# A change to a kernel

A Trainium2 kernel in raw Bass. Each change is traced through the code before it is run; then its result is given, and at the end why.

## The inputs

From the reference program:

~~~python
kernel_name = 'mk_audio_tower_d1_tok_audfeat1024_r4_a3ce44'
~~~

The reference program's inputs, by name, type and shape:

~~~text
x: float32 [64, 2, 4096]
L0_tok_W_embed: float32 [32, 2, 7]
L0_tok_b_embed: float32 [32]
L0_tok_W_proj: float32 [128, 512, 1]
L0_tok_b_proj: float32 [128]
L0_attn_W_in: float32 [256, 1024]
L0_attn_conv_w: float32 [512, 1, 4]
L0_attn_conv_b: float32 [512]
L0_attn_W_xproj: float32 [512, 33]
L0_attn_w_dt: float32 [512]
L0_attn_b_dt: float32 [512]
L0_attn_A_log: float32 [512, 16]
L0_attn_D_param: float32 [512]
L0_attn_W_out: float32 [512, 256]
L0_ffn_w_gate: float32 [256, 8]
L0_ffn_wi: float32 [8, 256, 512]
L0_ffn_wg: float32 [8, 256, 512]
L0_ffn_wo: float32 [8, 512, 256]
~~~

## The kernel

This version passes the check below. Parts that the changes do not touch are left out, as marked.

~~~python
from contextlib import ExitStack
import concourse.bass as bass
from concourse import mybir
ALU = mybir.AluOpType
ACT = mybir.ActivationFunctionType
AX_X = mybir.AxisListType.X
F32 = mybir.dt.float32
BF16 = mybir.dt.bfloat16
I32 = mybir.dt.int32
U32 = mybir.dt.uint32
P = 128
def audio_tower(nc, x, W_embed, b_embed, W_proj, b_proj, W_in, conv_w, conv_b, W_xproj, w_dt, b_dt, A_log,
                D_param, W_out, w_gate, wi, wg, wo, out):
    B, CI, L = x.shape
    CM, _, KW = W_embed.shape
    PAD = KW // 2
    T = W_proj.shape[0]
    DS = W_proj.shape[1] // CM
    C = L // DS
# ... lines 20 to 23 left out
    NK = C // P
    S = A_log.shape[1]
# ... lines 26 to 30 left out
    GB = 4
    GT = GB * T
# ... lines 33 to 35 left out
    EPS = 1e-5
    ROW = C + 2
    TOKENS = B * T
    REG = TOKENS + P
    NT = (2 * TOKENS - E) // P + E
    assert NT % 4 == 3
    MW = 2 * NK * H + NH * C
# ... lines 43 to 47 left out
    assert T == P and GT == 512 and C == 256 and NCH == 4 and G % 2 == 0 and S == 16 and H == 512
    rows_dram = nc.dram_tensor("expert_rows", [E * REG + P, ROW], F32).ap()
    ssm_dram = nc.dram_tensor("ssm_rows", [G, R, GT], F32).ap()
    h_dram = nc.dram_tensor("h_saved_rows", [G, P, GB * C], F32).ap()
    with ExitStack() as ctx:
        def sb(name, shape, dt=F32):
            return ctx.enter_context(nc.sbuf_tensor(name, shape, dt))
        def sem(name):
            return ctx.enter_context(nc.semaphore(name))
# ... lines 57 to 60 left out
        w_out_sb = sb("w_out_sb", [P, NCH, C])
        w_x = sb("w_x", [P, NCH, R])
        w_gate_sb = sb("w_gate_sb", [P, NK, E])
        diag_d = sb("diag_d", [P, NCH, P])
        diag_cw = sb("diag_cw", [P, NCH, TAPS, P])
        w_eff = sb("w_eff", [KX, T])
        a_neg = sb("a_neg", [P, NCH, S])
        cw = sb("cw", [P, NCH, TAPS])
        cb = sb("cb", [P, NCH])
        wdt = sb("wdt", [P, NCH])
        bdt = sb("bdt", [P, NCH])
        dpar = sb("dpar", [P, NCH])
# ... lines 73 to 79 stand in the diff
        SCN = NCH * GT
        arena = sb("arena", [P, E * MW])
        xc = [arena[:, i * SCN:(i + 1) * SCN].rearrange("p (c t) -> p c t", c=NCH) for i in range(2)]
        B_AT, C_AT, X_AT = 2 * SCN, 2 * SCN + S * GT, 2 * SCN + 2 * S * GT
        b_rep = arena[:, B_AT:B_AT + S * GT].rearrange("p (n t) -> p n t", n=S)
        c_rep = arena[:, C_AT:C_AT + S * GT].rearrange("p (n t) -> p n t", n=S)
        dBx = [arena[:, X_AT + i * SCN:X_AT + (i + 1) * SCN].rearrange("p (n t) -> p n t", n=QN) for i in range(2)]
        assert X_AT + 2 * SCN == E * MW
        w_moe = arena[:, :].rearrange("p (e m) -> p e m", e=E)
        delta = sb("delta", [P, NCH, GT])
        soft = sb("soft", [P, NCH, GT])
        u = sb("u", [P, NCH, GT])
        z = sb("z", [P, NCH, GT])
        yz = sb("yz", [P, NCH, GT])
        hc = [sb(f"hc{i}", [P, 2, GT]) for i in range(2)]
        XI = T + TAPS - 1
        xi = [sb(f"xi{i}", [P, GB, XI]) for i in range(2)]
        draw = sb("draw", [P, GT])
        ssm_sb = sb("ssm_sb", [R, GT])
        hnew = sb("hnew", [P, GB, C])
        hres = sb("hres", [P, GB, C])
        xw = sb("xw", [P, GB, NK, KX])
        xn = sb("xn", [P, GB, C])
        xnt = sb("xnt", [P, NK, GT])
        h2 = sb("h2", [P, GB, C])
        xt = [hres[0:KX, 2 * m:2 * m + 2, :].rearrange("p b c -> p (b c)") for m in range(2)]
        row = sb("row", [P, GB, ROW])
        xn2t = xn[:, :, :].rearrange("p (k b) c -> p k (b c)", k=NK)
        stat = sb("stat", [P, GB, 6])
        mv = sb("mv", [P, GB, 2])
        total = sb("total", [P, 2, GB])
        squares = sb("squares", [P, 2, GB])
        veps = sb("veps", [P, 2, GB])
        rstd = sb("rstd", [P, 2, GB])
        negm = sb("negm", [P, 2, GB])
# ... lines 115 to 117 left out
        einv = sb("einv", [P, GB])
# ... lines 119 to 122 left out
        slot = sb("slot", [P, 2, GB], U32)
        row2 = soft[:, :, :].rearrange("p c t -> p (c t)")[:, 0:GB * ROW].rearrange("p (b c) -> p b c", b=GB)
# ... lines 125 to 131 left out
        jlim = sb("jlim", [1, TOKENS // P])
        tile_no = sb("tile_no", [1, NT])
        cmp1 = z[0:1, 0, 0:E * (TOKENS // P)].rearrange("p (e j) -> p e j", e=E)
# ... lines 135 to 140 left out
        tab = sb("tab", [1, 2, NT + 4], I32)
        pad_at = sb("pad_at", [1, E], I32)
        pad_row = sb("pad_row", [P, ROW])
        XB = 4
        xg = [flat(delta[:, :, :])[:, i * ROW:(i + 1) * ROW] for i in range(XB)]
        xgt = [xnt[:, i, 0:C] for i in range(2)]
# ... lines 147 to 150 left out
        tok_id = [sb(f"tok_id{i}", [P, 1], U32) for i in range(XB)]
# ... lines 152 to 176 left out
        py = [psum[:, 4, 0:C], psum[:, 5, 0:C]]
# ... lines 178 to 183 left out
        s_const = sem("s_const")
        s_ctmp = sem("s_ctmp")
        s_zero = sem("s_zero")
        s_set = sem("s_set")
        s_diag = sem("s_diag")
        s_aexp = sem("s_aexp")
        s_wpt = sem("s_wpt")
        s_wptc = sem("s_wptc")
        s_weff = sem("s_weff")
        s_weffc = sem("s_weffc")
        x_loaded = sem("x_loaded")
        tx_full = sem("tx_full")
        tx_free = sem("tx_free")
        emb_full = sem("emb_full")
        emb_free = sem("emb_free")
        h_saved = sem("h_saved")
# ... lines 200 to 212 stand in the diff
        xnt_full = sem("xnt_full")
        xnt_free = sem("xnt_free")
        xi_full = sem("xi_full")
        xi_done = sem("xi_done")
        conv_full = sem("conv_full")
        conv_done = sem("conv_done")
        xc_ready = sem("xc_ready")
        xc_first = sem("xc_first")
        z_full = sem("z_full")
        z_free = sem("z_free")
# ... lines 223 to 250 left out
        row_ready = sem("row_ready")
        t_full = sem("t_full")
        xn2t_ready = sem("xn2t_ready")
        l_full = sem("l_full")
        lsub_ready = sem("lsub_ready")
        lexp_ready = sem("lexp_ready")
        second_exp = sem("second_exp")
        mask_ready = sem("mask_ready")
        n_full = sem("n_full")
        slot_ready = sem("slot_ready")
        scattered = sem("scattered")
        second_set = sem("second_set")
# ... lines 263 to 269 stand in the diff
        tab_ready = sem("tab_ready")
        pad_ready = sem("pad_ready")
        tile_loaded = [sem(f"tile_loaded{i}") for i in range(XB)]
        xg_turned = sem("xg_turned")
        xgt_ready = sem("xgt_ready")
        meta_ready = sem("meta_ready")
        gate_full = sem("gate_full")
        up_full = sem("up_full")
        silu_ready = sem("silu_ready")
        act_ready = sem("act_ready")
# ... lines 280 to 294 left out
        def steps(step, tail):
            for g in range(G):
                step(g, g % 2, g == 0, g < 2, g < G - 2, g == G - 1)
            tail(G - 1)
        def load_windows(eng, g, batches):
            for b in batches:
                def win(first_row, rows_, cut, width):
                    at0 = first_row * DS - PAD + cut
# ... lines 303 to 314 left out
        def _(sp):
# ... lines 316 to 344 left out
            def spread(dst, g, first, count):
                src = ssm_dram[bass.ds(g, 1), first:first + count, :]
                return sp.dma_start(dst, bass.AP(tensor=src.tensor, offset=src.offset, ap=[[0, P], [1, count * GT]]))
# ... lines 348 to 370 left out
            sp.wait_ge(s_set, 1)
            sp.dma_start(rows_dram[E * REG:E * REG + P, :], pad_row[:, :]).then_inc(padded, 16)
            def step(g, par, first, second, more, last):
                if not first:
# ... lines 375 to 377 left out
                if not first:
# ... lines 379 to 397 left out
            def tail(g):
# ... lines 399 to 401 left out
                free_for(C_AT + 2 * QN * GT, (hc_ready, NOWN * G - 4), (hc_pool, NPL * G))
# ... lines 403 to 405 left out
            steps(step, tail)
            sp.wait_ge(pad_ready, 1)
            for e in range(E):
                r = sp.value_load(pad_at[0:1, e:e + 1], min_val=0, max_val=E * REG)
                sp.dma_start(rows_dram[bass.ds(r, P), :], pad_row[:, :]).then_inc(padded, 16)
# ... lines 411 to 413 left out
            def load_tile(i, k, first):
                if not first:
# ... lines 416 to 418 left out
                sp.dma_start(xg[k], rows_dram[bass.ds(r, P), :]).then_inc(tile_loaded[k], 16)
# ... lines 420 to 429 left out
        def _(pool):
# ... lines 431 to 433 left out
            pool.affine_select(out=ident[:, :], in_=ident[:, :], compare_op=ALU.not_equal, fill=1.0, base=0,
                               pattern=[[-1, P]], channel_multiplier=1).then_inc(s_const, 1)
            pool.affine_select(out=below[:, :], in_=below[:, :], compare_op=ALU.is_gt, fill=0.0, base=0,
                               pattern=[[1, P]], channel_multiplier=-1).then_inc(s_const, 1)
# ... lines 438 to 442 left out
            pool.dma_start(w_x[:, :, :], W_xproj.rearrange("(c p) r -> p c r", p=P)).then_inc(s_wts, 16)
            pool.dma_start(w_out_sb[:, :, :], W_out.rearrange("(c p) n -> p c n", p=P)).then_inc(s_wts, 16)
            pool.dma_start(w_gate_sb[:, :, :], w_gate.rearrange("(k p) n -> p k n", p=P)).then_inc(s_wts, 16)
            pool.iota(key_w[:, :, :], pattern=[[0, GB], [-1, E]], base=E, channel_multiplier=0,
                      allow_small_or_imprecise_dtypes=True).then_inc(s_const, 1)
            pool.iota(ebase[:, :], pattern=[[REG, E]], base=0, channel_multiplier=0,
                      allow_small_or_imprecise_dtypes=True).then_inc(s_const, 1)
            pool.iota(jlim[:, :], pattern=[[P, TOKENS // P]], base=0, channel_multiplier=0,
                      allow_small_or_imprecise_dtypes=True).then_inc(s_const, 1)
            pool.iota(tile_no[:, :], pattern=[[1, NT]], base=0, channel_multiplier=0,
# ... lines 453 to 460 stand in the diff
                if c == (1 if g == 0 else 0):
                    pool.wait_ge(ln_ready, g + 1)
                pool.wait_ge(relu_ready, NCH * g + c + 1)
                pool.tensor_tensor(delta[:, c, :], delta[:, c, :], soft[:, c, :], ALU.add).then_inc(delta_ready, 1)
            def make_u(g, par, c):
                pool.wait_ge(delta_ready, NCH * g + c + 1)
                ahead(pool, dbx_ready, UN * (g - 1) + NQ * (c + 1))
                if c < 2:
                    ahead(pool, sum_done, HU * (g - 1) + nth_sum[21] + 1)
                pool.tensor_tensor(u[:, c, :], delta[:, c, :], xc[par][:, c, :], ALU.mult).then_inc(u_ready, 1)
            def make_dbx(g, k):
                c, q = k // NQ, k % NQ
                if q == 0:
                    pool.wait_ge(u_ready, NCH * g + c + 1)
                if c == 0:
                    pool.wait_ge(b_loaded[q], 16 * (g + 1))
                ahead(pool, scan_done, HU * g + 2 * k - 2)
                if g == 0 and k == 0:
                    two = u[:, 0, :].rearrange("p (a t) -> p a t", a=1).broadcast_to([P, 2, GT])
                    pool.tensor_tensor(dBx[0][:, 0:2, :], two, b_rep[:, 0:2, :], ALU.mult).then_inc(dbx_first, 1)
                    pool.tensor_tensor(dBx[0][:, 2:4, :], two, b_rep[:, 2:4, :], ALU.mult).then_inc(dbx_ready, 1)
# ... lines 482 to 496 stand in the diff
                pool.tensor_tensor(row[:, :, C + 1:C + 2], einv[:, :].rearrange("p (b a) -> p b a", a=1),
                                   esecond[:, :].rearrange("p (b a) -> p b a", a=1), ALU.mult).then_inc(second_set, 1)
            def times_c(g, k):
                pool.wait_ge(scan_done, HU * g + k + 1)
                j = k % HC
                if k < HC:
                    pool.wait_ge(c_loaded[j // 2], 16 * (g + 1))
                pool.tensor_tensor(ON_POOL[k], ON_POOL[k], flat(c_rep[:, 2 * j:2 * j + 2, :]), ALU.mult).then_inc(hc_pool, 1)
# ... lines 505 to 510 stand in the diff
                        in_=row[:, b, :], in_offset=None).then_inc(scattered, 16)
            def step(g, par, first, second, more, last):
                add_delta(g, 0)
# ... lines 514 to 545 stand in the diff
                pool.wait_ge(slot_ready, g + 1)
                for k, src in ((0, row2), (1, row)):
                    for b in range(GB):
                        pool.indirect_dma_start(
# ... lines 550 to 562 stand in the diff
                pool.wait_ge(y_ready, i + 1)
                if not first:
                    pool.wait_ge(added, 16 * i)
                pool.sem_inc(passed, 1)
                pool.indirect_dma_start(
                    out=out.rearrange("b o l -> (b o) l"),
                    out_offset=bass.IndirectOffsetOnAxis(ap=tok_id[k][:, 0:1], axis=0), in_=yt[k % 2],
                    in_offset=None, bounds_check=TOKENS - 1, oob_is_err=False, compute_op=ALU.add).then_inc(added, 16)
            for k in range(XB):
                add_tile(k, k, k == 0)
# ... lines 573 to 578 left out
        def _(actq):
# ... lines 580 to 585 left out
            actq.activation(wpt.rearrange("p j t -> p (j t)"), bank_a, ACT.Copy).then_inc(s_wptc, 1)
            actq.wait_ge(s_weff, 1)
            actq.activation(w_eff[:, :], bank_b[0:KX, 0:T], ACT.Copy).then_inc(s_weffc, 1)
            def evac_xt(g, m):
# ... lines 590 to 593 left out
                nc.scalar.activation(xt[m], bank_a[0:KX, :], ACT.Copy).then_inc(tx_free, 1)
            def evac_h(g, m):
# ... lines 596 to 599 left out
                for b in (2 * m, 2 * m + 1):
                    last = nc.scalar.activation(hnew[:, b, :], bank_a[:, (b % 2) * C:(b % 2 + 1) * C], ACT.Identity,
                                                accum_out=total[:, 0, b:b + 1])
                last.then_inc(emb_free, 1)
            def centre(g):
                actq.wait_ge(emb_free, 2 * g + 2)
                nc.scalar.activation(negm[:, 0, :], total[:, 0, :], ACT.Copy, scale=-1.0 / C).then_inc(centred, 1)
            def square(g, part):
                if part == 0:
                    actq.wait_ge(centred, g + 1)
                    ahead(actq, xnt_full, NK * g)
                    ahead(actq, sum_done, HU * (g - 2) + nth_sum[26] + 1)
                    ahead(actq, l_full, g - 2)
                for b in (2 * part, 2 * part + 1):
# ... lines 614 to 620 stand in the diff
                    actq.wait_ge(xnt_full, NK * min(g + 3, G))
                    actq.wait_ge(sum_done, HU * g + nth_sum[26] + 1)
                    ahead(actq, l_full, g)
                for b in (2 * part, 2 * part + 1):
                    last = nc.scalar.activation(xn[:, b, :], h2[:, b, :], ACT.Identity, accum_out=total[:, 1, b:b + 1])
                last.then_inc(summed2, 1)
            def square2(g, part):
                pair = slice(2 * part, 2 * part + 2)
                actq.wait_ge(summed2, 2 * g + part + 1)
                nc.scalar.activation(negm[:, 1, pair], total[:, 1, pair], ACT.Copy, scale=-1.0 / C).then_inc(centred2, 1)
                actq.wait_ge(centred2, 2 * g + part + 1)
                for b in (2 * part, 2 * part + 1):
# ... lines 633 to 658 stand in the diff
                    ahead(actq, xnt_full, NK * g)
                    ahead(actq, sum_done, HU * (g - 2) + nth_sum[26] + 1)
                    ahead(actq, l_full, g - 2)
                for b in (2 * part, 2 * part + 1):
                    last = nc.scalar.activation(xn[:, b, :], hnew[:, b, :], ACT.Identity, scale=rstd[:, 0, b:b + 1],
                                                bias=shift[:, 0, b:b + 1])
                if part == 1:
                    last.then_inc(xn_ready, 1)
            def evac_xnt(g, k):
                actq.wait_ge(xnt_full, NK * g + k + 1)
                nc.scalar.activation(xnt[:, k, :], bank_a, ACT.Copy).then_inc(xnt_free, 1)
            def evac_xi(g, c, bank=bank_a):
                actq.wait_ge(xi_full, NCH * g + c + 1)
                ahead(actq, conv_full, NCH * g + c - 1)
                nc.scalar.activation(xi[c % 2][:, :, TAPS - 1:XI], bank.rearrange("p (b t) -> p b t", b=GB), ACT.Copy)\
                    .then_inc(xi_done, 1)
            def evac_conv(g, par, c, bank=bank_a):
# ... lines 676 to 679 left out
                nc.scalar.activation(xc[par][:, c, :], bank, ACT.Identity, bias=cb[:, c:c + 1]).then_inc(conv_done, 1)
            def conv_silu_first(c, bank):
                actq.wait_ge(conv_full, c + 1)
                done = xc_ready if c >= NCH - 2 else xc_first
                nc.scalar.activation(xc[0][:, c, :], bank, ACT.Silu, bias=cb[:, c:c + 1]).then_inc(conv_done, 1)
                actq.wait_ge(conv_done, c + 1)
                actq.sem_inc(done, 1)
                if c == NCH - 1:
                    load_exp_and_ln()
            def evac_ssm_first():
                actq.wait_ge(ssm_full, 1)
                nc.scalar.activation(ssm_sb[:, :], ssm_bank[0:R, :], ACT.Copy).then_inc(ssm_done, 1)
            def softplus_first():
                actq.wait_ge(draw_loaded, 16)
                nc.scalar.activation(soft[:, 0, :], draw[:, :], ACT.Abs, scale=wdt[:, 0:1], bias=bdt[:, 0:1])\
                    .then_inc(abs_first, 1)
                actq.wait_ge(abs_first, 1)
                nc.scalar.activation(soft[:, 0, :], soft[:, 0, :], ACT.Exp, scale=-1.0).then_inc(sexp_first, 1)
                actq.wait_ge(sexp_first, 1)
                nc.scalar.activation(soft[:, 0, :], soft[:, 0, :], ACT.Ln, bias=1.0).then_inc(ln_first, 1)
                softplus_relu(0, 0)
                evac_z(0, 0)
                for c in range(1, NCH):
                    nc.scalar.activation(soft[:, c, :], draw[:, :], ACT.Abs, scale=wdt[:, c:c + 1],
                                         bias=bdt[:, c:c + 1]).then_inc(abs_ready, 1)
            def softplus_exp_rest():
                actq.wait_ge(abs_ready, NCH - 1)
                nc.scalar.activation(soft[:, 1:, :], soft[:, 1:, :], ACT.Exp, scale=-1.0).then_inc(sexp_ready, 1)
            def softplus_ln_rest():
                actq.wait_ge(sexp_ready, 1)
                nc.scalar.activation(soft[:, 1:, :], soft[:, 1:, :], ACT.Ln, bias=1.0).then_inc(ln_ready, 1)
            def silu_x(g, par):
# ... lines 712 to 714 left out
                nc.scalar.activation(xc[par][:, NCH - 1, :], bank_a, ACT.Silu, bias=cb[:, NCH - 1:NCH])\
                    .then_inc(xc_ready, 1)
                load_exp_and_ln()
            def evac_ssm(g):
                actq.wait_ge(ssm_full, g + 1)
                ahead(actq, ssm_stored, 16 * g)
                nc.scalar.activation(ssm_sb[:, :], bank_a[0:R, :], ACT.Copy).then_inc(ssm_done, 1)
            def softplus_abs(g, c):
# ... lines 723 to 725 left out
                nc.scalar.activation(soft[:, c, :], draw[:, :], ACT.Abs, scale=wdt[:, c:c + 1], bias=bdt[:, c:c + 1])\
                    .then_inc(abs_ready, 1)
            def softplus_exp(g):
                actq.wait_ge(abs_ready, NCH * (g + 1) - 1)
                nc.scalar.activation(soft[:, :, :], soft[:, :, :], ACT.Exp, scale=-1.0).then_inc(sexp_ready, 1)
            def softplus_ln(g):
                actq.wait_ge(sexp_ready, g + 1)
                nc.scalar.activation(soft[:, :, :], soft[:, :, :], ACT.Ln, bias=1.0).then_inc(ln_ready, 1)
            def softplus_relu(g, c):
                ahead(actq, u_ready, NCH * (g - 1) + c + 1)
                ahead(actq, dA_ready, HU * (g - 1) + HC * (c + 1))
                nc.scalar.activation(delta[:, c, :], draw[:, :], ACT.Relu, scale=wdt[:, c:c + 1], bias=bdt[:, c:c + 1])\
                    .then_inc(relu_ready, 1)
            def evac_z(g, c):
                actq.wait_ge(z_full, NCH * g + c + 1)
                ahead(actq, gate_done, NCH * (g - 1) + c + 1)
                nc.scalar.activation(z[:, c, :], bank_a, ACT.Copy).then_inc(z_free, 1)
# ... lines 743 to 745 left out
            def exps(g, k):
# ... lines 747 to 756 left out
                nc.scalar.activation(dst.rearrange("p i (b t) -> p (i b) t", b=GB)[:, :, 0:1],
                                     zeros[:, :].rearrange("p (b a) -> p b a", a=1), ACT.Copy)
                for i in range(2):
# ... lines 760 to 762 left out
                    last = nc.scalar.activation(o, d, ACT.Exp, scale=a_neg[:, c, n:n + 1])
                last.then_inc(dA_ready, 1)
            def norm2(g, part):
                if part == 0:
                    actq.wait_ge(pow2, g + 1)
                    ahead(actq, scattered, 16 * 2 * GB * g)
                for b in (2 * part, 2 * part + 1):
                    last = nc.scalar.activation(row[:, b, 0:C], h2[:, b, :], ACT.Identity, scale=rstd[:, 1, b:b + 1],
                                                bias=shift[:, 1, b:b + 1])
                if part == 1:
                    last.then_inc(row_ready, 1)
            def evac_xn2t(g, k):
# ... lines 775 to 780 stand in the diff
                for b in range(GB):
                    last = nc.scalar.activation(row2[:, b, 0:C], h2[:, b, :], ACT.Identity, scale=rstd[:, 1, b:b + 1],
                                                bias=shift[:, 1, b:b + 1])
                last.then_inc(row_ready, 1)
            def copy_rows(g):
                actq.wait_ge(row_ready, g + 1)
                actq.wait_ge(scattered, 16 * 2 * GB * g)
                nc.scalar.activation(row[:, :, 0:C], row2[:, :, 0:C], ACT.Copy).then_inc(row_copied, 1)
            def router_exp(g):
                actq.wait_ge(lsub_ready, g + 1)
                nc.scalar.activation(r_ex, r_sub, ACT.Exp).then_inc(lexp_ready, 1)
            def second_gate(g):
# ... lines 793 to 798 stand in the diff
                for m in range(2):
                    evac_h(0, m)
# ... lines 801 to 810 stand in the diff
                    evac_xnt(0, k)
                evac_xi(0, 0, emb_pair[0])
                for c in range(NCH):
                    if c + 1 < NCH:
                        evac_xi(0, c + 1, emb_pair[(c + 1) % 2])
                    conv_silu_first(c, emb_pair[c % 2])
                evac_ssm_first()
                for m in range(2):
                    evac_xt(1, m)
                for m in range(2):
# ... lines 821 to 825 left out
            def step(g, par, first, second, more, last):
                for k in range(HU):
# ... lines 828 to 831 left out
                    if first and k == 3:
                        softplus_ln_rest()
                    if first and k in (3, 4, 5):
                        softplus_relu(0, k - 2)
                    if first and k == 0:
                        evac_z(0, 2)
                    if k == 1 and not first:
                        evac_z(g, 2)
                    if k == 2:
                        evac_z(g, 3)
# ... lines 842 to 848 stand in the diff
                        if k in (5, 6):
                            evac_xnt(g + 1, k - 5)
                        if k in (7, 14, 17):
                            evac_xi(g + 1, (7, 10, 14, 17).index(k))
                        if k in (10, 13, 16):
                            evac_conv(g + 1, 1 - par, (10, 13, 16).index(k), bank_a if k == 10 else bank_b)
                    if k == 10:
                        silu_z(g)
                        if not last:
                            evac_xi(g + 1, 1)
                        load_exp_and_ln()
                    if not first:
                        if k == 4:
                            softplus_relu(g, 2)
                            softplus_relu(g, 3)
                        if k in (6, 8):
                            sum2(g - 1, (k - 6) // 2)
# ... lines 866 to 872 stand in the diff
                            evac_xn2t(g - 1, (k - 20) // 2)
                        if k == 25:
                            router_exp(g - 1)
                        if k == 30:
                            second_gate(g - 1)
                    if not last:
                        if k == 19:
                            silu_x(g + 1, 1 - par)
                        if k == 21:
                            evac_ssm(g + 1)
# ... lines 883 to 887 left out
                    if not last:
                        if k in (24, 25, 27):
                            softplus_abs(g + 1, {24: 0, 25: 2, 27: 3}[k])
                        if k == 24:
                            softplus_abs(g + 1, 1)
                        if k == 27:
                            softplus_exp(g + 1)
                        if k == 28:
                            softplus_ln(g + 1)
                        if k == 29:
                            softplus_relu(g + 1, 0)
# ... lines 899 to 911 stand in the diff
                router_exp(g)
                copy_rows(g)
                second_gate(g)
            actq.wait_ge(s_zero, 2)
            front()
            actq.wait_ge(s_diag, N_DIAG + 1)
            exps(0, 0)
            softplus_exp_rest()
            evac_z(0, 1)
            steps(step, tail)
            def evac_x(i, k):
# ... lines 923 to 925 left out
                nc.scalar.activation(xgt[k % 2], px[:, 0:C], ACT.Copy).then_inc(xgt_ready, 1)
# ... lines 927 to 931 left out
            def weigh(i, k):
# ... lines 933 to 936 left out
                nc.scalar.activation(yt[k % 2], py[k % 2], ACT.Copy, scale=tok_w[k][:, 0:1]).then_inc(y_ready, 1)
            def tiles(i, first, last):
                number = 3 if last else XB
                for k in range(number):
# ... lines 941 to 943 left out
                    if not (first and k == 0):
# ... lines 945 to 952 left out
        def _(dve):
            dve.memset(band, 0.0).then_inc(s_band0, 1)
            dve.memset(e_last, 0.0).then_inc(s_band0, 1)
            dve.wait_ge(s_band0, 2)
            dve.memset(e_last[:, KX - 1:KX], 1.0)
            dve.memset(xw[:, :, :, :], 0.0).then_inc(s_band0, 1)
            dve.wait_ge(s_band0, 3)
            dve.memset(xw[:, :, :, KX - 1:KX], 1.0).then_inc(s_zero, 1)
            for i in range(2):
                dve.memset(xi[i][:, :, 0:TAPS - 1], 0.0)
            dve.memset(zeros[:, :], 0.0)
# ... lines 964 to 970 stand in the diff
                    last = nc.vector.bn_stats(stat[:, b, :], h2[:, b, :])
                last.then_inc(last_stats, 1)
                dve.wait_ge(last_stats, 1)
# ... lines 974 to 981 stand in the diff
                    dve.wait_ge(dbx_first, 1)
                elif k % 2 == 0 or (g == 0 and k == 1):
                    dve.wait_ge(dbx_ready, UN * g + k // 2 + 1)
                h = flat(dA[k % 2])
                src = flat(dBx[(k // 2) % 2][:, 2 * (k % 2):2 * (k % 2) + 2, :])
                if k in ON_POOL:
                    state_free(g, k)
                    out_ = ON_POOL[k]
                else:
                    out_ = h
                nc.vector.tensor_tensor_scan(out_, h, src, 0.0, ALU.mult, ALU.add).then_inc(scan_done, 1)
            def state_free(g, k):
# ... lines 994 to 1005 left out
                if k == 23:
                    ahead(dve, row_ready, g)
# ... lines 1008 to 1011 left out
            def times_c(g, k):
# ... lines 1013 to 1022 left out
                nc.vector.tensor_tensor(flat(hc[n % 2][:, :, :]), flat(dA[k % 2]), flat(c_rep[:, 2 * j:2 * j + 2, :]),
                                        ALU.mult).then_inc(hc_ready, 1)
            def gate_y(g, c):
# ... lines 1026 to 1029 left out
                nc.vector.tensor_tensor(yz[:, c, :], yacc[c % 2], z[:, c, :], ALU.mult).then_inc(gate_done, 1)
            def residual(g, m, bank=bank_b):
                dve.wait_ge(o_full, 2 * g + m + 1)
                if m == 0:
                    dve.wait_ge(hres_loaded, 16 * (g + 1))
                    ahead(dve, h2_stored, 16 * g)
                    ahead(dve, row_ready, g)
                dst = h2[:, 2 * m:2 * m + 2, :].rearrange("p b c -> p (b c)")
                src = hres[:, 2 * m:2 * m + 2, :].rearrange("p b c -> p (b c)")
                nc.vector.tensor_tensor(dst, bank, src, ALU.add).then_inc(h2_ready, 1)
# ... lines 1040 to 1051 left out
            def first_keys(g):
                dve.wait_ge(lexp_ready, g + 1)
                nc.vector.scalar_tensor_tensor(out=r_key, in0=r_sub, scalar=0.0, in1=key_w[:, :, :],
                                               op0=ALU.is_ge, op1=ALU.mult).then_inc(dv, 1)
# ... lines 1056 to 1058 left out
            def one_hot(g, n, k, done):
                after(g, n)
                nc.vector.tensor_tensor(oh[:, k, :, :], r_key, bc(kmax[:, :]), ALU.is_equal).then_inc(done, 1)
            def without_first(g):
                after(g, 4)
                nc.vector.scalar_tensor_tensor(out=r_rest, in0=oh[:, 0, :, :], scalar=-1.0e30, in1=r_sub,
                                               op0=ALU.mult, op1=ALU.add).then_inc(dv, 1)
            def exp_sum(g):
                nc.vector.tensor_reduce(esum[:, :], r_ex, AX_X, ALU.add).then_inc(dv, 1)
# ... lines 1068 to 1071 left out
            def exp_inverse(g):
                after(g, 6)
                ahead(dve, second_set, g)
                nc.vector.reciprocal(einv[:, :], esum[:, :]).then_inc(dv, 1)
# ... lines 1076 to 1078 left out
            def second_keys(g):
                after(g, 9)
                nc.vector.tensor_tensor(r_key, r_eq, key_w[:, :, :], ALU.mult).then_inc(dv, 1)
            def positions(g):
# ... lines 1083 to 1085 left out
                nc.vector.tensor_tensor(r_pos, earlier, cb_, ALU.add).then_inc(dv, 1)
            def new_counts(g):
                after(g, 12)
                nc.vector.tensor_tensor(counts[:, :], bank_b[:, GB * E:(GB + 1) * E], counts[:, :], ALU.add)\
                    .then_inc(dv, 1)
            def chosen_positions(g):
                after(g, 13)
                both = bank_b[:, 7 * GB * E:8 * GB * E].rearrange("p (k n) -> p k n", k=1).broadcast_to([P, 2, GB * E])
                nc.vector.tensor_tensor(r_at.rearrange("p k b e -> p k (b e)"), both,
                                        oh[:, :, :, :].rearrange("p k b e -> p k (b e)"), ALU.mult).then_inc(dv, 1)
            def slots(g):
                after(g, 14)
                nc.vector.tensor_reduce(r_slot, r_at, AX_X, ALU.add).then_inc(dv, 1)
            def slots_out(g):
                after(g, 15)
                nc.vector.tensor_copy(slot[:, :, :], r_slot).then_inc(slot_ready, 1)
            def front():
                dve.wait_ge(s_const, 9)
                dve.tensor_copy(counts[:, :], ebase[:, :]).then_inc(s_diag, 1)
                dve.wait_ge(s_par, 16 * N_PAR)
                for c in range(NCH):
                    for k in range(TAPS):
                        dve.tensor_scalar(diag_cw[:, c, k, :], ident[:, :], cw[:, c, k:k + 1], None, ALU.mult)\
                            .then_inc(s_diag, 1)
                dve.wait_ge(s_aexp, 1)
                dve.tensor_scalar(a_neg[:, :, :], a_neg[:, :, :], -1.0, None, ALU.mult)
                for c in range(NCH):
                    dve.tensor_scalar(diag_d[:, c, :], ident[:, :], dpar[:, c:c + 1], None, ALU.mult).then_inc(s_diag, 1)
                dve.wait_ge(s_diag, N_DIAG + 1)
            def step(g, par, first, second, more, last):
                for k in range(HU):
                    scan(g, k)
                    if k == 1 and not first:
# ... lines 1119 to 1126 left out
                    if not first:
# ... lines 1128 to 1145 left out
                    if not first:
# ... lines 1147 to 1193 left out
            steps(step, tail)
            base = ROUTER * G
            dve.wait_ge(slot_ready, G)
# ... lines 1197 to 1199 left out
            J = TOKENS // P
# ... lines 1201 to 1204 left out
            nc.vector.tensor_reduce(nt[:, :], cmp1, AX_X, ALU.add).then_inc(dv, 1)
            dve.wait_ge(dv, base + 3)
            nc.vector.tensor_tensor_scan(tend[:, :], ones_e[:, :], nt[:, :], 0.0, ALU.mult, ALU.add).then_inc(dv, 1)
# ... lines 1208 to 1213 left out
            nc.vector.tensor_reduce(e_of, cmp2, AX_X, ALU.add).then_inc(dv, 1)
            nc.vector.tensor_tensor(cmp3, cmp2, nt_b, ALU.mult).then_inc(dv, 1)
            dve.wait_ge(dv, base + 7)
            nc.vector.tensor_reduce(t_of, cmp3, AX_X, ALU.add).then_inc(dv, 1)
            dve.wait_ge(dv, base + 8)
            nc.vector.tensor_tensor(r_of, tile_no[:, :], t_of, ALU.subtract).then_inc(dv, 1)
            nc.vector.tensor_scalar(b_of, e_of, float(REG), None, ALU.mult).then_inc(dv, 1)
            dve.wait_ge(dv, base + 10)
            nc.vector.scalar_tensor_tensor(out=r_of, in0=r_of, scalar=float(P), in1=b_of,
                                           op0=ALU.mult, op1=ALU.add).then_inc(dv, 1)
            dve.wait_ge(dv, base + 11)
            nc.vector.tensor_scalar(tab[:, 1, 0:NT], r_of, float(E * REG), None, ALU.min).then_inc(dv, 1)
            nc.vector.tensor_scalar(tab[:, 0, 0:NT], e_of, float(E - 1), None, ALU.min).then_inc(dv, 1)
            dve.wait_ge(dv, base + 13)
            dve.sem_inc(tab_ready, 1)
            def meta(i, k):
# ... lines 1230 to 1236 stand in the diff
                dve.wait_ge(up_full, i + 1)
                if not (isinstance(i, int) and i < 2):
                    dve.wait_ge(at_full, i - 1)
                nc.vector.tensor_tensor(act[k % 2], pu[k % 2], sg[k % 2], ALU.mult).then_inc(act_ready, 1)
            def evac_at(i, k):
                dve.wait_ge(at_full, i + 1)
                if not (isinstance(i, int) and i < 2):
                    dve.wait_ge(y_full, i - 1)
                nc.vector.tensor_copy(actt[k % 2], pt).then_inc(actt_ready, 1)
            def tiles(i, first, last):
                number = 3 if last else XB
                for k in range(number):
                    if not (first and k == 0):
# ... lines 1250 to 1258 left out
        def _(pe):
            pe.wait_ge(s_emb, 16 * N_EMB)
            pe.wait_ge(s_const, 1)
# ... lines 1262 to 1366 left out
            def project_out(g, m, b):
                if m == 0 and b == 0:
                    pe.wait_ge(gate_done, NCH * (g + 1))
                    ahead(pe, slot_ready, g)
# ... lines 1371 to 1373 left out
                for c in range(NCH):
                    last = nc.tensor.matmul(bank_b[:, b * C:(b + 1) * C], yz[:, c, t0:t0 + T], w_out_sb[:, c, :],
# ... lines 1376 to 1378 left out
            def project_out_last(g, m, chunks):
# ... lines 1380 to 1385 left out
                for b in range(2):
                    t0 = (2 * m + b) * T
                    for c in chunks:
                        last = nc.tensor.matmul(bank[:, b * C:(b + 1) * C], yz[:, c, t0:t0 + T], w_out_sb[:, c, :],
# ... lines 1390 to 1392 left out
            def turn_row(g, k, src=row):
                if k == 0:
                    pe.wait_ge(row_ready, g + 1)
# ... lines 1396 to 1445 left out
            def step(g, par, first, second, more, last):
                for k in range(HU):
                    if k in (0, 1) and not (first and k == 0):
                        project_z(g, 2 + k, 0)
                    if k in (2, 3, 5, 6) and not first:
# ... lines 1451 to 1464 left out
                    if not first:
# ... lines 1466 to 1484 left out
            def tail(g):
                for m in range(2):
                    project_out_last(g, m, (NCH - 1,))
                pe.wait_ge(slot_ready, g)
                turn_row(g, 0, row2)
                turn_row(g, 1, row2)
# ... lines 1491 to 1494 left out
            steps(step, tail)
            pe.wait_ge(tab_ready, 1)
            pe.wait_ge(w_loaded, 16 * 3 * E)
            def turn_tile(i, k):
# ... lines 1499 to 1501 left out
                for q in range(NK):
                    last = nc.tensor.transpose(px[:, q * P:(q + 1) * P], xg[k][:, q * P:(q + 1) * P], ident[:, :])
                last.then_inc(xg_turned, 1)
            def hidden(i, k, e, base, dst, done):
# ... lines 1506 to 1509 left out
                last.then_inc(done, 1)
# ... lines 1511 to 1517 left out
            def down(i, k, e):
# ... lines 1519 to 1521 left out
                for q in range(NH):
                    w = w_moe[:, bass.ds(e, 1), 2 * NK * H + q * C:2 * NK * H + (q + 1) * C]\
# ... lines 1524 to 1529 left out
            def tiles(i, first, last):
                number = 3 if last else XB
                e = None
                for k in range(number):
                    t = i + k
                    e_before = expert(t - 1) if k == 0 and not first else e if k else None
# ... lines 1536 to 1542 left out
                    if not (first and k == 0):
                        turn_act(t - 1, (k - 1) % XB)
                    hidden(t, k, e, NK * H, pu, up_full)
                    if not (first and k == 0):
# ... lines 1547 to 1574 left out
~~~

## The check

Each version is built for the chip and then run in the instruction-level simulator with its race detector on. The run must end, and the outputs must be finite and agree with the reference within bounds. A version can fail by a data race, a semaphore race, a deadlock, NaN or inf, wrong values, a read of memory that it has not written, or a refusal by the build. The simulator fills memory that was never written with NaN and refuses most reads of bytes that still belong to an earlier tile. The race detector takes semaphore waits and drains, with what follows from them, as order. Queue order serves between TensorE's matmuls and transposes, except in the row-tile case below; on another engine it does not order a compute instruction's write after an earlier compute instruction's read, whatever the distance. It also counts as data races, when nothing orders them, two engines on one PSUM bank and 32-partition quadrant, reads included; two matmuls from different row tiles of one tiling mode into one bank and quadrant; and two Pool instructions in which different Q7 cores both read or both write the same 16 partitions, the cores being counted from each operand's start partition. A wait on an engine's compute instruction covers its earlier compute instructions. Most reads of SBUF or PSUM bytes last written under another tensor's name are refused, padding included.

## Change 1, to the kernel above

~~~diff
--- before.py
+++ after.py
@@ -73,7 +73,7 @@
         below = sb("below", [P, P], BF16)
         ones_bf = sb("ones_bf", [P, P], BF16)
         key_w = sb("key_w", [P, GB, E])
-        eps = sb("eps", [P, 1])
+        half = sb("half", [P, GB])
         zeros = sb("zeros", [P, 2 * GB])
         counts = sb("counts", [P, E])
         tokf = sb("tokf", [P, GB])
@@ -200,13 +200,13 @@
         hres_loaded = sem("hres_loaded")
         last_stats = sem("last_stats")
         last_means = sem("last_means")
-        last_ready = sem("last_ready")
         centred = sem("centred")
         summed2 = sem("summed2")
         centred2 = sem("centred2")
         stat1 = sem("stat1")
         stat2 = sem("stat2")
-        pow_step = [sem(f"pow_step{i}") for i in range(2)]
+        squared = [sem(f"squared{i}") for i in range(2)]
+        root_ready = [sem(f"root_ready{i}") for i in range(2)]
         pow1 = sem("pow1")
         pow2 = sem("pow2")
         xn_ready = sem("xn_ready")
@@ -263,7 +263,6 @@
         row_copied = sem("row_copied")
         last_set = sem("last_set")
         first_set = sem("first_set")
-        tok_step = sem("tok_step")
         dv = sem("dv")
         padded = sem("padded")
         w_loaded = sem("w_loaded")
@@ -453,8 +452,11 @@
                       allow_small_or_imprecise_dtypes=True).then_inc(s_const, 1)
             pool.iota(tokf[:, :], pattern=[[P, GB]], base=0, channel_multiplier=1,
                       allow_small_or_imprecise_dtypes=True).then_inc(s_const, 1)
-            pool.memset(eps[:, :], EPS).then_inc(s_const, 1)
+            pool.memset(half[:, :], -0.5).then_inc(s_const, 1)
             pool.memset(ones_bf[:, :], 1.0).then_inc(s_const, 1)
+            def inverse_root(g, which, ready):
+                pool.wait_ge(ready, g + 1)
+                pool.tensor_tensor(rstd[:, which, :], veps[:, which, :], half[:, :], ALU.pow).then_inc(root_ready[which], 1)
             def add_delta(g, c):
                 if g == 0 and c == 0:
                     pool.wait_ge(ln_first, 1)
@@ -482,15 +484,6 @@
                     return
                 rep = u[:, c, :].rearrange("p (a t) -> p a t", a=1).broadcast_to([P, QN, GT])
                 pool.tensor_tensor(dBx[k % 2], rep, b_rep[:, q * QN:(q + 1) * QN, :], ALU.mult).then_inc(dbx_ready, 1)
-            def first_row(g):
-                pool.wait_ge(slot_ready, g + 1)
-                pool.wait_ge(row_ready, g + 1)
-                pool.tensor_copy(row[:, :, C:C + 1].bitcast(I32), tokf[:, :].rearrange("p (b a) -> p b a", a=1))\
-                    .then_inc(tok_step, 1)
-                pool.tensor_copy(row[:, :, C + 1:C + 2], einv[:, :].rearrange("p (b a) -> p b a", a=1))\
-                    .then_inc(first_set, 1)
-                pool.wait_ge(tok_step, g + 1)
-                pool.tensor_scalar(tokf[:, :], tokf[:, :], float(GT), 1.0, ALU.add, ALU.mult)
             def second_row(g):
                 pool.wait_ge(scattered, 16 * (2 * GB * g + GB))
                 pool.wait_ge(second_exp, g + 1)
@@ -505,6 +498,7 @@
             def scatter(g, k, b0):
                 if b0 == 0:
                     pool.wait_ge((first_set, second_set)[k], g + 1)
+                    pool.wait_ge(slot_ready, g + 1)
                 for b in (b0, b0 + 1):
                     pool.indirect_dma_start(
                         out=rows_dram[:, :], out_offset=bass.IndirectOffsetOnAxis(ap=slot[:, k, b:b + 1], axis=0),
@@ -514,32 +508,34 @@
                 make_u(g, par, 0)
                 for k in range(UN):
                     make_dbx(g, k)
+                    if k == 1 and not last:
+                        inverse_root(g + 1, 0, stat1)
                     if k in (3 if first else 0, 6, 11):
                         c = {0: 1, 3: 1, 6: 2, 11: 3}[k]
                         add_delta(g, c)
                         make_u(g, par, c)
                     if not second:
-                        if k == 2:
-                            first_row(g - 2)
                         if k in (2, 3):
                             scatter(g - 2, 0, 2 * (k - 2))
                         if k == 4:
                             second_row(g - 2)
                         if k in (4, 5):
                             scatter(g - 2, 1, 2 * (k - 4))
+                    if k == 7 and not first:
+                        inverse_root(g - 1, 1, stat2)
                     if k in (8, 9, 10, 12, 13, 14):
                         times_c(g, {8: 12, 9: 15, 10: 18, 12: 21, 13: 23, 14: 26}[k])
             def scatter_last(g):
                 pool.wait_ge(row_ready, g + 1)
                 pool.wait_ge(mask_ready, g + 1)
                 weight = einv[:, :].rearrange("p (b a) -> p b a", a=1)
-                pool.tensor_copy(row2[:, :, C:C + 1].bitcast(I32), tokf[:, :].rearrange("p (b a) -> p b a", a=1))\
-                    .then_inc(last_set, 1)
+                pool.tensor_scalar(row2[:, :, C:C + 1], tokf[:, :].rearrange("p (b a) -> p b a", a=1), float(g * GT), 1.0,
+                                   ALU.add, ALU.mult).then_inc(last_set, 1)
                 pool.tensor_copy(row2[:, :, C + 1:C + 2], weight).then_inc(last_set, 1)
                 pool.wait_ge(row_copied, 1)
                 pool.wait_ge(second_exp, g + 1)
-                pool.tensor_copy(row[:, :, C:C + 1].bitcast(I32), tokf[:, :].rearrange("p (b a) -> p b a", a=1))\
-                    .then_inc(last_set, 1)
+                pool.tensor_scalar(row[:, :, C:C + 1], tokf[:, :].rearrange("p (b a) -> p b a", a=1), float(g * GT), 1.0,
+                                   ALU.add, ALU.mult).then_inc(last_set, 1)
                 pool.tensor_tensor(row[:, :, C + 1:C + 2], weight, esecond[:, :].rearrange("p (b a) -> p b a", a=1),
                                    ALU.mult).then_inc(last_set, 1)
                 pool.wait_ge(last_set, 4)
@@ -550,13 +546,15 @@
                             out=rows_dram[:, :], out_offset=bass.IndirectOffsetOnAxis(ap=slot[:, k, b:b + 1], axis=0),
                             in_=src[:, b, :], in_offset=None).then_inc(scattered, 16)
             def tail(g):
-                first_row(g - 1)
                 scatter(g - 1, 0, 0)
                 scatter(g - 1, 0, 2)
+                inverse_root(g, 1, stat2)
                 second_row(g - 1)
                 scatter(g - 1, 1, 0)
                 scatter(g - 1, 1, 2)
                 scatter_last(g)
+            pool.wait_ge(s_const, 9)
+            inverse_root(0, 0, stat1)
             steps(step, tail)
             pool.wait_ge(h2_stored, 16 * G)
             def add_tile(i, k, first):
@@ -614,7 +612,12 @@
                     last = nc.scalar.activation(xn[:, b, :], hnew[:, b, :], ACT.Square, bias=negm[:, 0, b:b + 1],
                                                 accum_out=squares[:, 0, b:b + 1])
                 if part == 1:
-                    last.then_inc(stat1, 1)
+                    last.then_inc(squared[0], 1)
+                    variance(g, 0, stat1)
+            def variance(g, which, ready):
+                actq.wait_ge(squared[which], g + 1)
+                nc.scalar.activation(veps[:, which, :], squares[:, which, :], ACT.Copy, scale=1.0 / C, bias=EPS)\
+                    .then_inc(ready, 1)
             def sum2(g, part):
                 actq.wait_ge(h2_ready, 2 * g + part + 1)
                 if part == 0:
@@ -633,26 +636,14 @@
                     last = nc.scalar.activation(xn[:, b, :], h2[:, b, :], ACT.Square, bias=negm[:, 1, b:b + 1],
                                                 accum_out=squares[:, 1, b:b + 1])
                 if part == 1:
-                    last.then_inc(stat2, 1)
-            def root(g, which, spread_of, scale, done):
-                step = pow_step[which]
-                nc.scalar.activation(veps[:, which, :], spread_of, ACT.Ln, scale=scale, bias=eps[:, 0:1]).then_inc(step, 1)
-                actq.wait_ge(step, 2 * g + 1)
-                nc.scalar.activation(rstd[:, which, :], veps[:, which, :], ACT.Exp, scale=-0.5).then_inc(step, 1)
-                actq.wait_ge(step, 2 * g + 2)
+                    last.then_inc(squared[1], 1)
+                    variance(g, 1, stat2)
+            def shifts(g, which, done):
+                actq.wait_ge(root_ready[which], g + 1)
                 for b in range(GB):
                     last = nc.scalar.activation(shift[:, which, b:b + 1], negm[:, which, b:b + 1], ACT.Copy,
                                                 scale=rstd[:, which, b:b + 1])
                 last.then_inc(done, 1)
-            def root1(g):
-                actq.wait_ge(stat1, g + 1)
-                root(g, 0, squares[:, 0, :], 1.0 / C, pow1)
-            def root2(g):
-                actq.wait_ge(stat2, g + 1)
-                root(g, 1, squares[:, 1, :], 1.0 / C, pow2)
-            def root2_last(g):
-                actq.wait_ge(last_ready, 1)
-                root(g, 1, mv[:, :, 1], 1.0, pow2)
             def norm1(g, part):
                 if part == 0:
                     actq.wait_ge(pow1, g + 1)
@@ -775,6 +766,11 @@
                 actq.wait_ge(t_full, NK * g + k + 1)
                 actq.wait_ge(sum_done, HU * g + nth_sum[26] + 1)
                 nc.scalar.activation(xn2t[:, k, :], bank_b, ACT.Copy).then_inc(xn2t_ready, 1)
+            def shifts_last(g):
+                actq.wait_ge(last_means, 1)
+                nc.scalar.activation(negm[:, 1, :], mv[:, :, 0], ACT.Copy, scale=-1.0)
+                nc.scalar.activation(veps[:, 1, :], mv[:, :, 1], ACT.Copy, bias=EPS).then_inc(stat2, 1)
+                shifts(g, 1, pow2)
             def norm2_last(g):
                 actq.wait_ge(pow2, g + 1)
                 actq.wait_ge(delta_ready, NCH * (g + 1))
@@ -793,6 +789,12 @@
                 actq.wait_ge(dv, ROUTER * g + 7)
                 ahead(actq, second_set, g)
                 nc.scalar.activation(esecond[:, :], second[:, :], ACT.Exp).then_inc(second_exp, 1)
+            def first_row(g):
+                actq.wait_ge(row_ready, g + 1)
+                nc.scalar.activation(row[:, :, C:C + 1], tokf[:, :].rearrange("p (b a) -> p b a", a=1), ACT.Copy,
+                                     bias=float(g * GT))
+                nc.scalar.activation(row[:, :, C + 1:C + 2], einv[:, :].rearrange("p (b a) -> p b a", a=1), ACT.Copy)\
+                    .then_inc(first_set, 1)
             def front():
                 for m in range(2):
                     evac_xt(0, m)
@@ -801,10 +803,9 @@
                 centre(0)
                 square(0, 0)
                 square(0, 1)
-                actq.wait_ge(s_const, 9)
-                root1(0)
                 actq.wait_ge(s_par, 16 * N_PAR)
                 actq.activation(a_neg[:, :, :], a_neg[:, :, :], ACT.Exp).then_inc(s_aexp, 1)
+                shifts(0, 0, pow1)
                 norm1(0, 0)
                 norm1(0, 1)
                 for k in range(NK):
@@ -842,7 +843,7 @@
                     if not last and not first and k == 0:
                         square(g + 1, 1)
                     if not last and k == 1:
-                        root1(g + 1)
+                        shifts(g + 1, 0, pow1)
                     if not last and k in (2, 3):
                         norm1(g + 1, k - 2)
                     if not last:
@@ -866,7 +867,7 @@
                         if k in (7, 9):
                             square2(g - 1, (k - 7) // 2)
                         if k == 13:
-                            root2(g - 1)
+                            shifts(g - 1, 1, pow2)
                         if k in (14, 16):
                             norm2(g - 1, (k - 14) // 2)
                         if k in (20, 22):
@@ -899,13 +900,15 @@
                             softplus_relu(g + 1, 1)
                         if k in (30, 31):
                             evac_z(g + 1, k - 30)
+                    if not first and k == 31:
+                        first_row(g - 1)
                     if more:
                         if k == 29:
                             centre(g + 2)
                         if k == 30:
                             square(g + 2, 0)
             def tail(g):
-                root2_last(g)
+                shifts_last(g)
                 norm2_last(g)
                 evac_xn2t(g, 0)
                 evac_xn2t(g, 1)
@@ -964,7 +967,7 @@
             dve.memset(ones_e[:, :], 1.0).then_inc(s_zero, 1)
             dve.memset(pad_row[:, :], 0.0).then_inc(s_band0, 1)
             dve.wait_ge(s_band0, 4)
-            dve.memset(pad_row[:, C:C + 1].bitcast(I32), TOKENS).then_inc(s_set, 1)
+            dve.memset(pad_row[:, C:C + 1], float(TOKENS)).then_inc(s_set, 1)
             def stats_last(g):
                 dve.wait_ge(h2_ready, 2 * g + 2)
                 for b in range(GB):
@@ -974,8 +977,6 @@
                 for b in range(GB):
                     last = nc.vector.bn_aggr(mv[:, b, :], stat[:, b, :])
                 last.then_inc(last_means, 1)
-                dve.wait_ge(last_means, 1)
-                nc.vector.tensor_scalar(negm[:, 1, :], mv[:, :, 0], -1.0, None, ALU.mult).then_inc(last_ready, 1)
             def scan(g, k):
                 dve.wait_ge(dA_ready, HU * g + k + 1)
                 if g == 0 and k == 0:
@@ -1230,7 +1231,7 @@
                 dve.wait_ge(tile_loaded[k], (16 * (i // XB + 1)) if isinstance(i, int) else (i - k) * (16 // XB) + 16)
                 if not (isinstance(i, int) and i < XB):
                     dve.wait_ge(added, 16 * (i - XB + 1))
-                nc.vector.tensor_copy(tok_id[k][:, :], xg[k][:, C:C + 1].bitcast(U32))
+                nc.vector.tensor_copy(tok_id[k][:, :], xg[k][:, C:C + 1])
                 nc.vector.tensor_copy(tok_w[k][:, :], xg[k][:, C + 1:C + 2]).then_inc(meta_ready, 1)
             def gated(i, k):
                 dve.wait_ge(silu_ready, i + 1)
~~~

### Trace

1. The hunks, in order.
   - `eps` becomes `half` [P, GB].
   - Semaphores `last_ready`, `pow_step` and `tok_step` go. `squared[2]` and `root_ready[2]` come.
   - Pool fills `half` with -0.5 and gains `inverse_root` (`veps`, `half` to `rstd`).
   - Pool `first_row` goes, and `scatter` gains a `slot_ready` wait.
   - Pool `step` gets roots after k 1 and k 7. `scatter_last` writes float ids. `tail` and the prologue get roots.
   - ACT gets `variance`, `shifts`, `shifts_last` and `first_row`. `front` loses its `s_const` wait.
   - DVE pads with `float(TOKENS)`, `stats_last` ends at `last_means`, and `meta` copies by value.

2. Is the new Pool instruction legal and defined? `pool.tensor_tensor(rstd[:, which, :], veps[:, which, :], half[:, :], ALU.pow)` has SBUF fp32 operands, all [128, 4]. The Trainium skill's GPSIMD page bars PSUM from this engine. On `pow` itself the skill does not say. `half` is one of the counted constants: one memset replaces another, so `s_const` still reaches 9, and Pool waits for 9 before `inverse_root(0, 0, stat1)`. Each Q7 core reads its own partitions. variance + EPS is positive, so the power is finite.

3. ACT no longer waits for `s_const` 9 in `front`, yet `first_row` reads `tokf`, an iota output. Is it ordered? `shifts(0, 0, pow1)` waits `root_ready[0] >= 1`, which Pool posts after its own wait of 9. That order carries over.

4. Data flow of root 0.
   - `square(g, 1)` posts `squared[0]` to g+1. `variance` waits g+1 and writes `veps`, posting `stat1` g+1. Pool waits g+1 and posts `root_ready[0]` g+1, for which `shifts` waits.
   - g=0 comes from the Pool prologue. g=1 comes after dbx 1 of step 0, and g=G-1 in step G-2. That makes G roots.
   - Overwriting `rstd[:, 0]` for g+1 follows `stat1` g+2, an ACT instruction after `norm1(g)`. This covers the older reads.
   - `veps` and `squares` are rewritten only after ACT has waited for `root_ready`. `shift` is rewritten after a chain that passes through the later `stat1`.

5. Root 1. `inverse_root(g - 1, 1, stat2)` runs for g=1..G-1, and the tail gives g=G-1, so there are again G. In `shifts_last`, the `negm` write has no increment, and `shifts` reads it next. The following `veps` write posts `stat2`, Pool waits for it, and ACT waits `root_ready[1] >= G`. A wait on an engine's compute instruction covers its earlier compute instructions, so the read is ordered. The old readers of `negm[:, 1]` were covered by `pow2` in `norm2(G-2)`. `mv` is final at `last_means` 1.

6. Can Pool and ACT block each other?
   - Step g, Pool k=1: dbx 1 needs `scan_done` HU*g, which is step g-1 complete, whose exps ACT has already issued. `stat1` g+2 comes from ACT k=0, or from `front` when g=0 (its last lines are left out). ACT then waits at k=1.
   - Pool k=7: dbx 7 needs 12 scans. `stat2` comes at ACT k=9, and dbx 0..7 feed scans 0..15, enough for ACT to get there. ACT waits only at k=13. Pool's k=6 work needs `relu_ready` for c=2, given at ACT k=4.
   - Tail: `scatter(G-2)` needs `first_set` G-1, posted at ACT k=31 of step G-1, and `slot_ready` G-1 from DVE. `stat2` G needs `last_means`. `second_row(G-2)` then frees the last `exp_inverse`. No printed wait forms a ring.

7. `first_row(g-1)` on ACT, ids: `row[:, :, C:C+1]` = tokf + g*512, with tokf = b*128 + p. The old code kept a running +512, giving the same ids. `pad_row` holds float TOKENS, and `meta` converts fp32 to U32 by value, so 0..TOKENS-1 stay exact and a pad id exceeds `bounds_check`. `scatter_last` uses float(g * GT), also by value. All writers and the reader changed together.

8. `first_row`, write hazards. The columns C and C+1 were last read by scatters of the group before. `norm2` waits `scattered` 16*2*GB*g for its own g, so both choices are out. PE reads only columns 0:C. `second_row` overwrites C+1 after `scattered` 16*(2*GB*g + GB).

9. `first_row`, read of `einv`. The old Pool version waited for `slot_ready`, which is past `exp_inverse`. The new one prints only `actq.wait_ge(row_ready, g + 1)`. The neighbour before it, `second_gate(g - 1)` at k=30, waits `dv >= ROUTER*g + 7`. Is `einv` within 7? `exp_inverse` waits for 6 and `second_keys` waits for 9. `second_gate` reads `second` at 7, so `einv` is probably increment 8, one past the wait. Another cover exists: `exps` reuses the two `dA` buffers, so ACT waits for DVE progress to about scan 29 when it issues exps 31, and one more scan when a next step exists. Such a wait covers all earlier DVE instructions. Whether `exp_inverse` stands before that scan is in left-out lines (747 to 756, 1128 to 1145). ACT expects increment 7 by k=30 and the whole router seems to end with the step, so a DVE place around k=28 or 29 is likely; in the last step the margin is thinnest.

10. Overwriting `einv`: `exp_inverse(g)` waits `second_set` g. That follows `second_row(g-1)`, which follows scatters that waited for ACT's `first_set`. The new ACT read is therefore ordered before it.

11. Slots: `scatter` with b0=0 now waits `slot_ready` g+1 itself, so the offsets are ready. `second_row` reads `einv` behind those scatters. `scatter_last` still waits `mask_ready` for its own `einv`.

12. Weighing. Counts, values and the Pool/ACT handshake close. The riskiest access is ACT's read of `einv` in `first_row`. No printed wait names it, and the DVE progress wait in `exps` is its likely cover. Should that fall short, a data race would be the first failure, with a refused `pow` less likely. No failure follows from the printed lines, so the forecast leans narrowly to a pass.

Verdict before the run: it passes the check (chance of passing: 57 in 100).

### Result

The version passed the check. It also gave the right result on a Trainium2 chip.

## Why change 1 passed

A near version failed with a data race:

~~~text
RaceCondition: Single-core race (core 0)
READ(negm) without proper synchronization with prior op WRITE(negm) which is Activation instruction #2677, but this READ is only synchronized with Activation instructions through #2676.
Prior Instruction I-7600 : ACT Activation out=[dt.float32@negm_set+4:[[8, 128], [1, 4]]] in=[dt.float32@mv_set:[[8, 128], [2, 4]], 0, -1, 0] func=ActivationFunctionType.Copy 
Current Instruction I-7602 : ACT Activation wait:S[root_ready1]>=16 out=[dt.float32@shift_set+4:[[8, 128], [1, 1]]] in=[dt.float32@negm_set+4:[[8, 128], [1, 1]], 0, dt.float32@rstd_set+4:[[8, 128], [1, 1]], 0] func=ActivationFunctionType.Copy 
~~~

From that version to this one:

~~~diff
--- before.py
+++ after.py
@@ -769,6 +769,6 @@
             def shifts_last(g):
                 actq.wait_ge(last_means, 1)
+                nc.scalar.activation(negm[:, 1, :], mv[:, :, 0], ACT.Copy, scale=-1.0)
                 nc.scalar.activation(veps[:, 1, :], mv[:, :, 1], ACT.Copy, bias=EPS).then_inc(stat2, 1)
-                nc.scalar.activation(negm[:, 1, :], mv[:, :, 0], ACT.Copy, scale=-1.0)
                 shifts(g, 1, pow2)
             def norm2_last(g):
~~~

The new `shifts_last` moves the negated mean from DVE to ACT, and its `negm` write carries no increment. The next reader is `shifts`, on the same engine. By the check's rule, queue order on ACT does not order this pair, but a wait on an engine's compute instruction covers its earlier compute instructions.

In this version the `negm` write stands before the `veps` write, which ends in `.then_inc(stat2, 1)`. Pool waits for `stat2` in `inverse_root`, then posts `root_ready[1]`. `actq.wait_ge(root_ready[which], g + 1)` therefore carries the `veps` write and all ACT work before it, `negm` included.

The near version issued the `negm` write after the `veps` write. The message names the write to `negm_set+4` as Activation instruction #2677, while the read after `wait:S[root_ready1]>=16` was synchronized only through #2676, which is the `veps` write. The order of the two lines decides. In the earlier kernel DVE wrote `negm` and posted `last_ready`, for which `root2_last` waited.

The Trainium skill's VectorE page supports the need for such a wait. A same-engine read-after-write is not safe by queue order, and a ScalarE accumulator output used as the next op's `scale` was read stale on trn2. How the near version behaves on a chip is not run.

The trace in hindsight. The forecast was right. Step 5 decided it: it noted that the `negm` write has no increment and closed it by the `veps` write that posts `stat2`. Step 12, however, ranked another access as the riskiest.

Recounted: dbx 7 waits for 2*7 - 2 = 12 scans, and there are G roots of each kind, with G = 16 by the message's wait value.

Step 9 rested on left-out lines and guessed that `einv` is increment 8 and that `exps` reaches about scan 29. The simulator's pass settles that the `einv` read is ordered, though not by which line. It also settles that the build takes `pow` on Pool. Step 8's claim about PE's columns, and part of step 6, also rest on left-out lines.

To carry over. When a result moves onto an engine that later reads it back, and its write has no increment of its own, check that it is issued before the compute instruction whose increment the reader's wait leads back to, even through another engine.
